# A change to a kernel

A Trainium2 kernel in Tile. Each change is traced through the code before it is run; then its result is given, and at the end why.

## The inputs

From the reference program:

~~~python
kernel_name = 'mk_decoder_preln_d2_seqx_r8_54b733'
~~~

The reference program's inputs, by name, type and shape:

~~~text
x: float32 [64, 64, 128]
ctx_1024: float32 [64, 64, 128]
mask_1x1xSxS2_bk0: bool [1, 1, 64, 64]
L0_attn_w_dw: float32 [128, 3]
L0_attn_w_pw: float32 [128, 128]
L0_attn_w_qkv: float32 [384, 128]
L0_attn_w_o: float32 [128, 128]
L0_attn_w_gate: float32 [128, 128]
L0_attn_b_gate: float32 [128]
L0_attn_ln_g: float32 [128]
L0_attn_ln_b: float32 [128]
L0_attn_w_moe_gate: float32 [4, 128]
L0_attn_w1: float32 [4, 512, 128]
L0_attn_b1: float32 [4, 512]
L0_attn_w2: float32 [4, 128, 512]
L0_attn_b2: float32 [4, 128]
L0_xattn_g1: float32 [128]
L0_xattn_b1: float32 [128]
L0_xattn_g2: float32 [128]
L0_xattn_b2: float32 [128]
L0_xattn_Wq: float32 [128, 1024]
L0_xattn_Wkv: float32 [128, 2048]
L0_xattn_Wout: float32 [1024, 128]
L0_ffn_router_w: float32 [8, 128]
L0_ffn_rg: float32 [8, 128, 512]
L0_ffn_ru: float32 [8, 128, 512]
L0_ffn_rd: float32 [8, 512, 128]
L0_ffn_sg: float32 [128, 1024]
L0_ffn_su: float32 [128, 1024]
L0_ffn_sd: float32 [1024, 128]
L1_attn_Wq: float32 [128, 128]
L1_attn_bq: float32 [128]
L1_attn_Wk: float32 [128, 128]
L1_attn_bk: float32 [128]
L1_attn_Wv: float32 [128, 128]
L1_attn_bv: float32 [128]
L1_attn_Wo: float32 [128, 128]
L1_attn_bo: float32 [128]
L1_xattn_Wq: float32 [128, 1024]
L1_xattn_Wk: float32 [128, 1024]
L1_xattn_Wv: float32 [128, 1024]
L1_xattn_Wo: float32 [1024, 128]
L1_xattn_rel_bias: float32 [16, 32]
L1_ffn_router_w: float32 [8, 128]
L1_ffn_router_b: float32 [8]
L1_ffn_expert_w: float32 [8, 128, 128]
L1_ffn_expert_b: float32 [8, 128]
~~~

## The kernel

This version passes the check below. Parts that the changes do not touch are left out, as marked.

~~~python
from contextlib import ExitStack
import concourse.bass as bass
import concourse.tile as tile
from concourse import mybir
from concourse._compat import with_exitstack
F32 = mybir.dt.float32
I32 = mybir.dt.int32
U8 = mybir.dt.uint8
AF = mybir.ActivationFunctionType
ALU = mybir.AluOpType
AX = mybir.AxisListType.X
PSUM = bass.MemoryType.PSUM
DRAM = bass.MemoryType.DRAM
P = 128
D = 128
S = 64
NB = 64
NTOK = NB * S
NG = 8
TG = 4
EPS = 1e-5
# ... lines 22 to 24 left out
E1 = 8
CAP = max(int(1.25 * NTOK / E1), 1)
NSLOT = E1 * CAP
C_ID, C_BT, C_ST, C_ONE = 0, 128, 256, 384
C_COS, C_SIN, C_CAUS, C_HM, C_BM = 512, 520, 528, 592, 608
C_REV, C_SLOT, C_TRASH, C_MHALF = 610, 618, 626, 658
C_N = 662
A_DW, A_LNG, A_LNB, A_MG, A_B1 = 0, 3, 4, 5, 9
A_PW, A_QK, A_V, A_O, A_G = 25, 153, 665, 793, 921
# ... lines 34 to 36 left out
R1_BV, R1_BO, R1_RB, R1_EB = 0, 128, 256, 264
R1_N = 1288
L_BQ, L_BK, L_RW, L_Q, L_K, L_V, L_O = 0, 1, 2, 10, 138, 266, 394
L_N = 522
@with_exitstack
def decoder(ctx: ExitStack, tc: tile.TileContext, io: dict, out: bass.AP):
    nc = tc.nc
    fixed = [False]
    def in_order(ins):
        return tc.keep_in_program_order(ins) if fixed[0] else ins
    def mm(*args, **kwargs):
# ... lines 48 to 53 stand in the diff
    def at(slot, place, f, *args):
        todo.setdefault((slot, place), []).append((f, args))
    def run_todo():
        fixed[0] = True
        for key in sorted(todo):
            for f, args in todo[key]:
                f(*args)
        fixed[0] = False
        todo.clear()
    const = ctx.enter_context(tc.tile_pool(name="const", bufs=1))
    resid = ctx.enter_context(tc.tile_pool(name="resid", bufs=1))
    dram = ctx.enter_context(tc.tile_pool(name="dram", bufs=1, space=DRAM))
    cst = const.tile([P, C_N], F32, tag="cst", name="cst")
    nc.sync.dma_start(out=cst, in_=io["cst"])
    ident = cst[:, C_ID : C_ID + P]
    ones = cst[:, C_ONE : C_ONE + P]
    ones_row = cst[0:1, C_ONE : C_ONE + P]
    x_in = io["x"].rearrange("(g i b) s d -> g (b s) i d", g=NG, i=TG)
    c_in = io["ctx"].rearrange("(g i b) s d -> g (b s) i d", g=NG, i=TG)
    o_out = out.rearrange("(g i b) s d -> g (b s) i d", g=NG, i=TG)
    xres = [resid.tile([P, TG, D], F32, tag=f"x{g}", name=f"x{g}") for g in range(NG)]
    sidx = resid.tile([P, NG * TG, 2], I32, tag="sidx", name="sidx")
    gidx = resid.tile([P, NG * TG, 2], I32, tag="gidx", name="gidx")
    wtop = resid.tile([P, NG * TG, 2], F32, tag="wtop", name="wtop")
    xg_dram = dram.tile([NSLOT, D], F32, tag="xg", name="xg_dram")
    y_dram = dram.tile([NSLOT + 1, D], F32, tag="yd", name="y_dram")
    banks = {}
    def psum_pool(stack, name, **bufs):
        assert sum(bufs.values()) == 8
        banks.update(bufs, pool=stack.enter_context(tc.tile_pool(name=name, bufs=2, space=PSUM)))
# ... lines 84 to 100 stand in the diff
        nc.vector.tensor_tensor(out=v2, in0=r, in1=r, op=ALU.mult)
# ... lines 102 to 114 stand in the diff
        return ap.unsqueeze(2).to_broadcast([ap.shape[0], ap.shape[1], n])
    def mid(ap, n):
        return ap.unsqueeze(1).to_broadcast([ap.shape[0], n, ap.shape[1]])
    def split_b(pt):
        return pt.rearrange("p i t -> p (i t)").rearrange("p (b t) -> p b t", b=8)
    def glu(dst, w_g, w_u, c, rhs, n, pool, nm):
        pg = psum("sc", [P, n], f"gg_{nm}")
        mm(pg, lhsT=w_g[:, c * P : (c + 1) * P], rhs=rhs, start=True, stop=True)
        pu = psum("mm", [P, n], f"gu_{nm}")
        mm(pu, lhsT=w_u[:, c * P : (c + 1) * P], rhs=rhs, start=True, stop=True)
        th = pool.tile([P, n], F32, tag="th", name=f"gth_{nm}")
        nc.scalar.activation(th, pg, AF.Tanh, scale=0.5)
# ... lines 127 to 144 stand in the diff
    wp1 = ctx.enter_context(tc.tile_pool(name="w1", bufs=1))
    layer0 = ctx.enter_context(ExitStack())
    wp0 = layer0.enter_context(tc.tile_pool(name="w0", bufs=1))
    pa = ExitStack()
    wpa = pa.enter_context(tc.tile_pool(name="w0a", bufs=1))
    nc.sync.dma_start(out=xres[0], in_=x_in[0])
    wa = wpa.tile([P, A_N], F32, tag="wa", name="wa")
    nc.sync.dma_start(out=wa, in_=io["wa"])
# ... lines 153 to 162 left out
    for g in range(1, NG):
        nc.sync.dma_start(out=xres[g], in_=x_in[g])
# ... lines 165 to 170 left out
    rwT = wp0.tile([P, E1], F32, tag="rwT", name="rwT")
# ... lines 172 to 178 left out
    wl = wp1.tile([P, L_N], F32, tag="wl", name="wl")
    nc.sync.dma_start(out=wl, in_=io["wl"])
    rows1 = wp1.tile([1, R1_EB], F32, tag="rows1", name="rows1")
    nc.sync.dma_start(out=rows1, in_=io["rows1"][:, 0:R1_EB])
    eb = wp1.tile([E1, D], F32, tag="eb", name="eb")
    nc.sync.dma_start(
        out=eb, in_=io["rows1"][0, R1_EB : R1_EB + E1 * D].rearrange("(e d) -> e d", d=D)
# ... lines 186 to 198 left out
    ew = wp1.tile([P, E1 * D], F32, tag="ew", name="ew")
    nc.sync.dma_start(out=ew, in_=io["ew"])
    with pa:
        psum_pool(pa, "psA", mm=2, sc=2, tp=1, av=1, ph=2)
        sm = pa.enter_context(tc.tile_pool(name="smA", bufs=2))
        fk = pa.enter_context(tc.tile_pool(name="fkA", bufs=2))
        wk = pa.enter_context(tc.tile_pool(name="wkA", bufs=2))
        big = pa.enter_context(tc.tile_pool(name="bigA", bufs=2))
        zero = big.tile([P, 512], F32, tag="hid", name="zero", bufs=3)
        nc.gpsimd.memset(zero, 0.0)
        for n in range(NSLOT // 512):
# ... lines 210 to 212 left out
        nc.sync.dma_start(out=y_dram[NSLOT : NSLOT + 1, :], in_=zero[0:1, 0:D])
        def once(shape, nm):
            return sm.tile(shape, F32, tag=nm, name=nm, bufs=1)
        bgh = once([P, 1], "bgh")
        nc.vector.tensor_scalar(bgh, bg, 0.5, None, ALU.mult)
        hm4 = once([P, 4], "hm4a")
        nc.vector.tensor_reduce(
            out=hm4, in_=cst[:, C_HM : C_HM + 16].rearrange("p (r c) -> p c r", c=4), axis=AX, op=ALU.add
        )
        bt = cst[:, C_BT : C_BT + P]
# ... lines 223 to 225 left out
        for k, col in enumerate((C_COS, C_SIN)):
            tab = once([P, 16, 8], f"tab{k}")
            nc.vector.tensor_copy(tab, mid(cst[:, col : col + 8], 16))
            pt = psum("tp", [P, P], f"rot{k}")
            nc.tensor.transpose(pt, tab.rearrange("p h d -> p (h d)"), ident)
            t = once([P, S], f"rot{k}")
            nc.vector.tensor_copy(t, pt[:, 0:S])
            rot.append(mid(t, 8))
        vz = []
        for n in range(2):
            v = big.tile([P, 8, 8, 2, 9], F32, tag=f"vz{n}", name=f"vza{n}", bufs=1)
            for u in range(2):
                for w in range(2):
                    rs = slice(S * u, S * u + S)
                    if u == w:
                        nc.gpsimd.memset(v[rs, :, :, w, 8:9], 1.0)
                    else:
                        nc.gpsimd.memset(v[rs, :, :, w, :], 0.0)
            vz.append(v)
# ... lines 245 to 247 left out
        def phi_rotated(x1T, k, nm):
            ts = []
            for w in range(2):
                pq = psum("mm", [P, 8, S], f"pq_{nm}{w}")
                col = A_QK + P * (2 * w + k)
                mm(flat(pq), lhsT=wa[:, col : col + P], rhs=flat(x1T), start=True, stop=True)
                t = wk.tile([P, 8, S], F32, tag=f"t{w}", name=f"t{w}_{nm}")
                nc.vector.tensor_tensor(out=t, in0=pq, in1=rot[w], op=ALU.mult)
                ts.append(t)
# ... lines 257 to 260 left out
            ph = fk.tile([P, 8, S], F32, tag=f"phi{k}", name=f"phi_{nm}")
            nc.vector.scalar_tensor_tensor(ph, z, 0.0, e, ALU.max, ALU.add)
            return ph
        def l0_attn(g):
            x4 = xres[g]
            mv = ln_stats(sm, x4, f"a{g}")
            r = inv_sqrt(sm, mv[:, :, 1], EPS, f"a{g}")
            h0 = fk.tile([P, TG, D], F32, tag="h0", name=f"h0_{g}")
            normalise(h0, x4, mv, r)
            pt = transpose4(h0, f"a{g}")
            hp = fk.tile([P, 8, S + 2], F32, tag="hp", name=f"hp_{g}")
            nc.gpsimd.memset(hp[:, :, 0:2], 0.0)
            nc.scalar.copy(
                hp[:, :, 2 : S + 2], split_b(pt)
            )
            y = fk.tile([P, 8, S], F32, tag="y", name=f"y_{g}")
            nc.vector.tensor_scalar(y, hp[:, :, 2 : S + 2], wa[:, A_DW + 2 : A_DW + 3], None, ALU.mult)
            for t in (1, 0):
                nc.vector.scalar_tensor_tensor(
                    y, hp[:, :, t : t + S], wa[:, A_DW + t : A_DW + t + 1], y, ALU.mult, ALU.add
# ... lines 281 to 283 left out
            x1T = fk.tile([P, 8, S], F32, tag="x1T", name=f"x1T_{g}")
# ... lines 285 to 288 left out
            qx = big.tile([P, 2, 2, 512], F32, tag="qx", name=f"qxa_{g}", bufs=1)
            for u in range(2):
                for e in range(2):
                    c = 2 * e + u
                    if u:
                        nc.vector.tensor_scalar(qx[:, u, e, :], flat(phq), hm4[:, c : c + 1], None, ALU.mult)
# ... lines 295 to 309 left out
            for u in range(2):
                rs = slice(S * u, S * u + S)
                nc.scalar.copy(v[rs, :, :, u, 0:8], pv[rs])
            yn = fk.tile([P, TG, 8, 2, 8], F32, tag="yn", name=f"yn_{g}")
            for hb in range(2):
                sT = []
                for rp in range(2):
                    psc = [psum("sc", [P, 4, 2, S], f"sc_{g}_{hb}_{rp}_{r}") for r in range(2)]
                    for n4 in range(4):
                        ts_ = slice((4 * hb + n4) * S, (4 * hb + n4 + 1) * S)
                        for r in range(2):
                            rs = slice(32 * (2 * rp + r), 32 * (2 * rp + r) + 32)
# ... lines 322 to 360 left out
            pt = transpose4(yn.rearrange("p i j u m -> p i (j u m)"), f"at{g}")
# ... lines 362 to 372 left out
            po = psum("mm", [P, 512], f"po_{g}")
# ... lines 374 to 382 left out
            mv = ln_stats(sm, x2, f"m{g}")
# ... lines 384 to 387 left out
            pt = transpose4(hn, f"m{g}")
            hT = fk.tile([P, TG, P], F32, tag="hT", name=f"hT_{g}")
# ... lines 390 to 392 left out
            pl = psum("mm", [P, TG, E0], f"pl_{g}")
# ... lines 394 to 406 left out
            pb = psum("mm", [P, TG, D], f"pb_{g}")
# ... lines 408 to 411 left out
        def l0_experts(g, hTf, gw):
            x4 = xres[g]
            for ex in range(E0):
                hid = big.tile([P, 4, 512], F32, tag="hid", name=f"hid_{g}_{ex}", bufs=3)
                for c in range(4):
                    ph = psum("ph", [P, 512], f"ph_{g}_{ex}_{c}")
                    mm(ph, lhsT=w1T[:, ex, c * P : (c + 1) * P], rhs=hTf, start=True, stop=True)
                    col = A_B1 + ex * 4 + c
# ... lines 420 to 438 left out
    with ExitStack() as pa:
        psum_pool(pa, "psX", mm=3, sc=2, tp=1, av=2)
        sm = pa.enter_context(tc.tile_pool(name="smX", bufs=2))
        io_p = pa.enter_context(tc.tile_pool(name="ioX", bufs=2))
        fk = pa.enter_context(tc.tile_pool(name="fkX", bufs=1))
        wk = pa.enter_context(tc.tile_pool(name="wkX", bufs=2))
        big = pa.enter_context(tc.tile_pool(name="bigX", bufs=1))
        wqk = big.tile([P, 16, D], F32, tag="wqk", name="wqk")
        wvo = big.tile([P, 16, D], F32, tag="wvo", name="wvo")
        def by_features(w, t, nm):
            for h in range(2):
                pt = transpose4(w[:, 512 * h : 512 * h + 512].rearrange("p (c d) -> p c d", d=P), f"w{nm}{h}")
# ... lines 451 to 460 left out
        for nm, dst, left, right in (("qk", wqk, wqT, wkT), ("vo", wvo, wvT, wout)):
# ... lines 462 to 484 left out
        def latent_rows(s):
            g, x4 = s.g, xres[s.g]
            mv = ln_stats(sm, x4, f"l{g}")
# ... lines 488 to 493 left out
        def context_rows(s):
            g = s.g
            mv = ln_stats(sm, s.cg, f"c{g}")
# ... lines 497 to 499 left out
        def keys_by_feature(s, k):
            if k:
                s.kvT = fk.tile([P, 8, 2, S], F32, tag="kvT", name=f"kvT_{s.g}", bufs=2)
            pt = transpose4(s.ll if k else s.cn, f"{'l' if k else 'c'}{s.g}")
# ... lines 504 to 510 left out
        def keys_by_row(s, h):
            if h == 0:
                s.kvN = fk.tile([P, 8, D], F32, tag="kvN", name=f"kvN_{s.g}", bufs=2)
            pt = transpose4(s.kvT[:, 4 * h : 4 * h + 4].rearrange("p b c t -> p b (c t)"), f"n{s.g}_{h}")
            nc.scalar.copy(s.kvN[:, 4 * h : 4 * h + 4, :], pt)
        def queries(s, hg, h):
# ... lines 517 to 545 left out
        def keys_first(s, b, hf):
            nm = f"{s.g}_{b}_{hf}"
            pt = transpose4(s.pr[b, hf], f"p{nm}")
            s.pT[hf] = wk.tile([P, 4, P], F32, tag="pT", name=f"pT_{nm}", bufs=2)
# ... lines 550 to 562 left out
        def output(s, i):
# ... lines 564 to 572 left out
            xt = xres[s.g][:, i, :]
            nc.vector.tensor_tensor(out=xt, in0=pz, in1=xt, op=ALU.add)
        def ffn_rows(s):
            g, x4 = s.g, xres[s.g]
            mv = ln_stats(sm, x4, f"f{g}")
            r = inv_sqrt(sm, mv[:, :, 1], EPS, f"f{g}")
            s.xf = io_p.tile([P, TG, D], F32, tag="xf", name=f"xf_{g}")
            normalise(s.xf, x4, mv, r)
            s.rr = inv_sqrt(sm, var_after(sm, mv[:, :, 1], r, f"f{g}"), EPS32, f"f2{g}")
        def ffn_features(s):
            pt = transpose4(s.xf, f"f{s.g}")
            s.xfT = fk.tile([P, TG, P], F32, tag="xfT", name=f"xfT_{s.g}", bufs=2)
            nc.scalar.copy(s.xfT, pt)
        def ffn_route(s):
            g = s.g
            ts_ = slice(TG * g, TG * g + TG)
            pl = psum("mm", [P, TG, E1], f"rl_{g}")
            for i in range(TG):
                mm(pl[:, i, :], lhsT=s.xfT[:, i, :], rhs=rwT, start=True, stop=True)
            lg = sm.tile([P, TG, E1], F32, tag="lg", name=f"lg_{g}")
            nc.vector.tensor_tensor(out=lg, in0=pl, in1=bcast(s.rr, E1), op=ALU.mult)
            e = exp_shifted(sm, lg, E1, f"f{g}")
            top = sm.tile([P, TG, 2], F32, tag="top", name=f"top_{g}")
            nc.vector.tensor_reduce(out=top[:, :, 0], in_=e, axis=AX, op=ALU.max)
            oh1 = first_max(sm, e, top[:, :, 0], E1, f"f1{g}")
            nc.vector.scalar_tensor_tensor(e, oh1, -2.0, e, ALU.mult, ALU.add)
            nc.vector.tensor_reduce(out=top[:, :, 1], in_=e, axis=AX, op=ALU.max)
            oh2 = first_max(sm, e, top[:, :, 1], E1, f"f2{g}")
            tot = sm.tile([P, TG], F32, tag="tot", name=f"tot_{g}")
            nc.vector.tensor_tensor(out=tot, in0=top[:, :, 0], in1=top[:, :, 1], op=ALU.add)
            nc.vector.reciprocal(tot, tot)
            nc.vector.tensor_scalar(tot, tot, 0.5, None, ALU.mult)
            nc.vector.tensor_tensor(out=wtop[:, ts_, :], in0=top, in1=bcast(tot, 2), op=ALU.mult)
            s.oh = (oh1, oh2)
            s.msk = sm.tile([P, TG, E1], F32, tag="msk", name=f"msk_{g}")
            nc.vector.tensor_tensor(out=s.msk, in0=oh1, in1=oh2, op=ALU.add)
            s.before = sm.tile([P, TG, E1], F32, tag="before", name=f"before_{g}")
            nc.vector.tensor_copy(s.before[:, 0, :], earlier[0])
            for i in range(TG - 1):
                nc.vector.tensor_tensor(
                    out=s.before[:, i + 1, :], in0=s.before[:, i, :], in1=s.msk[:, i, :], op=ALU.add
                )
            run = sm.tile([P, E1], F32, tag="run", name=f"run_{g}")
            nc.vector.tensor_tensor(out=run, in0=s.before[:, TG - 1, :], in1=s.msk[:, TG - 1, :], op=ALU.add)
            earlier[0] = run
        def ffn_places(s):
            g = s.g
            ts_ = slice(TG * g, TG * g + TG)
# ... lines 621 to 626 left out
            nc.vector.tensor_tensor(
                out=sl, in0=pp, in1=mid(cst[:, C_SLOT : C_SLOT + E1], TG), op=ALU.add
            )
            tr = cst[:, C_TRASH + TG * g : C_TRASH + TG * g + TG]
            nc.vector.tensor_tensor(out=sl, in0=sl, in1=bcast(tr, E1), op=ALU.subtract)
            nc.vector.tensor_tensor(out=sl, in0=sl, in1=kp, op=ALU.mult)
            for k, oh in enumerate(s.oh):
                nc.vector.tensor_tensor(out=oh, in0=oh, in1=sl, op=ALU.mult)
                si = sm.tile([P, TG], F32, tag="si", name=f"si_{g}_{k}")
                nc.vector.tensor_reduce(out=si, in_=oh, axis=AX, op=ALU.add)
                nc.vector.tensor_tensor(out=si, in0=si, in1=tr, op=ALU.add)
                nc.vector.tensor_copy(sidx[:, ts_, k], si)
                nc.vector.tensor_scalar(si, si, float(NSLOT), None, ALU.min)
                nc.vector.tensor_copy(gidx[:, ts_, k], si)
        def dispatch(s, i):
            for k in range(2):
                in_order(
                    nc.gpsimd.indirect_dma_start(
                        out=xg_dram[:, :],
                        out_offset=bass.IndirectOffsetOnAxis(ap=sidx[:, TG * s.g + i, k : k + 1], axis=0),
                        in_=s.xf[:, i, :],
                        in_offset=None,
                        bounds_check=NSLOT - 1,
                        oob_is_err=False,
                    )
                )
        def shared(s, c):
            if c % 4 == 0:
                s.hid[c // 4] = big.tile([P, 4, 512], F32, tag="hid", name=f"sh_{s.g}_{c // 4}", bufs=3)
# ... lines 656 to 662 left out
            nc.vector.scalar_tensor_tensor(th, th, 1.0, pg, ALU.add, ALU.mult)
            nc.vector.tensor_tensor(out=s.hid[c // 4][:, c % 4, :], in0=th, in1=pu, op=ALU.mult)
        def shared_out(s, i):
# ... lines 666 to 674 left out
            xt = xres[s.g][:, i, :]
            nc.vector.scalar_tensor_tensor(xt, pe, 0.5, xt, ALU.mult, ALU.add)
        (X_S0, X_Q0, X_T0, X_S1, X_G, X_T1, X_U0, X_Q1, X_U1, ONE_T, X_Z, ONE_M) = range(12)
        earlier = [run]
        for g in range(NG):
            s = Group()
# ... lines 681 to 685 left out
            at(t - 8, ONE_T, keys_by_feature, s, 1)
            at(t - 7, ONE_T, keys_by_feature, s, 0)
            at(t - 6, ONE_T, keys_by_row, s, 0)
            at(t - 5, ONE_T, keys_by_row, s, 1)
            for hg in range(2):
                for h in range(0, 16, 2):
                    at(t - 6 + 4 * hg + h // 4, X_Q1 if h % 4 else X_Q0, queries, s, hg, h)
            for b in range(8):
                for hf, (sc, tr, su_) in enumerate(((X_S0, X_T0, X_U0), (X_S1, X_T1, X_U1))):
                    at(t + b - 1, sc, scores, s, b, hf)
                    at(t + b, tr, keys_first, s, b, hf)
                    at(t + b, su_, sums, s, b, hf)
            for i in range(TG):
                at(t + 2 * i + 2, X_Z, output, s, i)
            at(t + 8, ONE_M, ffn_rows, s)
            at(t + 9, ONE_T, ffn_features, s)
            at(t + 10, ONE_M, ffn_route, s)
            at(t + 12, ONE_M, ffn_places, s)
            for i in range(TG):
                at(t + 13 + i, ONE_M, dispatch, s, i)
# ... lines 706 to 709 left out
    with ExitStack() as pb:
        psum_pool(pb, "psB", mm=2, sc=3, tp=1, av=2)
        wp = pb.enter_context(tc.tile_pool(name="wB", bufs=2))
        wk = pb.enter_context(tc.tile_pool(name="wkB", bufs=2))
        NT = CAP // P
        HC = CAP // 2
        for ex in range(E1):
            rg = wp.tile([P, 512], F32, tag="rg", name=f"rg_{ex}")
            nc.sync.dma_start(out=rg, in_=io["rg"][ex])
            ru = wp.tile([P, 512], F32, tag="ru", name=f"ru_{ex}")
            nc.scalar.dma_start(out=ru, in_=io["ru"][ex])
            rd = wp.tile([P, 4, D], F32, tag="rd", name=f"rd_{ex}")
            nc.sync.dma_start(out=rd, in_=io["rd"][ex].rearrange("(c p) h -> p c h", p=P))
            xe = wk.tile([P, NT, D], F32, tag="xe", name=f"xe_{ex}")
            rows_e = xg_dram[ex * CAP : (ex + 1) * CAP, :].rearrange("(i p) d -> p i d", p=P)
            nc.sync.dma_start(out=xe, in_=rows_e)
            xeT = wk.tile([P, NT, P], F32, tag="xeT", name=f"xeT_{ex}")
            pt = transpose4(xe, f"xe{ex}")
            nc.scalar.copy(xeT[:, 0:4, :], pt)
            pt = psum("tp", [P, P], f"pt_xe{ex}")
            nc.tensor.transpose(pt, xe[:, 4, :], ident)
            nc.scalar.copy(xeT[:, 4, :], pt)
            xeTf = xeT.rearrange("p i t -> p (i t)")
            hid = wk.tile([P, 4, CAP], F32, tag="hidB", name=f"hidB_{ex}")
            for c in range(4):
                for t in range(2):
                    ts_ = slice(t * HC, (t + 1) * HC)
                    glu(hid[:, c, ts_], rg, ru, c, xeTf[:, ts_], HC, wk, f"e{ex}_{c}_{t}")
            ye = wk.tile([P, NT, D], F32, tag="ye", name=f"ye_{ex}")
            for i in range(NT):
                py = psum("av", [P, D], f"py_{ex}_{i}")
# ... lines 741 to 748 left out
                nc.scalar.copy(ye[:, i, :], py)
            nc.scalar.dma_start(
                out=y_dram[ex * CAP : (ex + 1) * CAP, :].rearrange("(i p) d -> p i d", p=P), in_=ye
            )
    layer0.close()
    with ExitStack() as pc:
        psum_pool(pc, "psC", mm=2, sc=2, tp=1, av=2, py=1)
        sm = pc.enter_context(tc.tile_pool(name="smC", bufs=2))
        io_p = pc.enter_context(tc.tile_pool(name="ioC", bufs=2))
        fk = pc.enter_context(tc.tile_pool(name="fkC", bufs=2))
        wk = pc.enter_context(tc.tile_pool(name="wkC", bufs=2))
        big = pc.enter_context(tc.tile_pool(name="bigC", bufs=1))
        bq = wl[:, L_BQ : L_BQ + 1]
        bk = wl[:, L_BK : L_BK + 1]
        hm4 = sm.tile([P, 4], F32, tag="hm4", name="hm4", bufs=1)
        nc.vector.tensor_reduce(
            out=hm4, in_=cst[:, C_HM : C_HM + 16].rearrange("p (r c) -> p c r", c=4), axis=AX, op=ALU.add
        )
        bkm = sm.tile([P, 4], F32, tag="bkm", name="bkm", bufs=1)
        nc.vector.tensor_scalar(bkm, hm4, bk, None, ALU.mult)
        vz = []
        for n in range(2):
            v = big.tile([P, 8, 8, 2, 9], F32, tag=f"vz{n}", name=f"vz{n}")
            for u in range(2):
                for w in range(2):
                    rs = slice(S * u, S * u + S)
                    if u == w:
                        nc.gpsimd.memset(v[rs, :, :, w, 8:9], 1.0)
                    else:
                        nc.gpsimd.memset(v[rs, :, :, w, :], 0.0)
            vz.append(v)
        pbv = psum("mm", [P, P], "pbv")
        mm(pbv, lhsT=rows1[:, R1_BV : R1_BV + D], rhs=ones_row, start=True, stop=True)
        bvb = sm.tile([P, P], F32, tag="bvb", name="bvb", bufs=1)
        nc.scalar.copy(bvb, pbv)
        pbo = psum("mm", [P, D], "pbo")
        mm(pbo, lhsT=ones_row, rhs=rows1[:, R1_BO : R1_BO + D], start=True, stop=False)
        mm(pbo, lhsT=bvb, rhs=wl[:, L_O : L_O + P], start=False, stop=True)
        bob = sm.tile([P, D], F32, tag="bob", name="bob", bufs=1)
        nc.scalar.copy(bob, pbo)
# ... lines 789 to 793 left out
        pb = psum("mm", [P, 8, S], "relb")
        for k in range(S):
            for u in range(2):
                mm(
                    pb[S * u : S * u + S, :, k],
                    lhsT=onehot[:, S - 1 - k : 2 * S - 1 - k],
                    rhs=relb[:, u * 8 : u * 8 + 8],
                    start=True,
                    stop=True,
                )
        bn = big.tile([P, 8, S], F32, tag="bn", name="bn")
        nc.vector.scalar_tensor_tensor(bn, pb, 8.0, mid(mk, 8), ALU.mult, ALU.mult)
        nc.vector.tensor_scalar(mk, mk, 1.0, -NEG, ALU.subtract, ALU.mult)
        nc.vector.tensor_tensor(out=bn, in0=bn, in1=mid(mk, 8), op=ALU.add)
# ... lines 808 to 841 stand in the diff
            pr = wk.tile([P, 8, S], F32, tag="p", name=f"p_{nm}", bufs=6)
            nc.vector.tensor_tensor(
                out=pr, in0=psc.rearrange("p j k -> p (j k)").rearrange("p (a k) -> p a k", k=S), in1=bias, op=ALU.add
            )
            nmx = sm.tile([P, 8], F32, tag="nmx", name=f"nmx_{nm}", bufs=6)
            nc.vector.tensor_reduce(out=nmx, in_=pr, axis=AX, op=ALU.max, negate=True)
            nc.gpsimd.tensor_tensor(out=pr, in0=pr, in1=bcast(nmx, S), op=ALU.add)
            nc.scalar.activation(pr, pr, AF.Exp, scale=scale)
            if whole:
                rs = sm.tile([P, 8], F32, tag="rsum", name=f"rsum_{nm}", bufs=6)
                nc.vector.tensor_reduce(out=rs, in_=pr, axis=AX, op=ALU.add)
                nc.vector.reciprocal(rs, rs)
                nc.gpsimd.tensor_tensor(out=pr, in0=pr, in1=bcast(rs, S), op=ALU.mult)
            return pr
        def keys_first(pr, nm):
            pt = transpose4(pr.rearrange("p a k -> p (a k)").rearrange("p (j k) -> p j k", k=P), f"p{nm}")
# ... lines 858 to 864 stand in the diff
        def attn_features(s):
            s.hTa = by_feature(s.h, "a", s.g).rearrange("p i t -> p (i t)")
        def attn_qk(s):
            g = s.g
            pq = psum("mm", [P, 512], f"aq_{g}")
            mm(pq, lhsT=wl[:, L_Q : L_Q + P], rhs=s.hTa, start=True, stop=True)
            s.aq = fk.tile([P, 512], F32, tag="aqT", name=f"aqT_{g}")
# ... lines 872 to 878 stand in the diff
                else:
                    nc.scalar.activation(
                        s.kx[:, c, :], pk, AF.Identity, scale=hm4[:, c : c + 1], bias=bkm[:, c : c + 1]
                    )
        def attn_v(s):
            pv = psum("mm", [P, 8, 8, 8], f"av_{s.g}")
            wv = wl[:, L_V : L_V + P].rearrange("p (j u m) -> p u j m", u=2, m=8)
            for n in range(8):
# ... lines 887 to 895 left out
            for u in range(2):
                rs = slice(S * u, S * u + S)
                nc.scalar.copy(s.vz[rs, :, :, u, 0:8], pv[rs])
            s.y = fk.tile([P, TG, 8, 2, 8], F32, tag="ay", name=f"ay_{s.g}")
        def attn_scores(s, ip, rp):
            psc = [psum("sc", [P, 2, 4, S], f"asc_{s.g}_{ip}_{rp}_{r}") for r in range(2)]
            for i2 in range(2):
                for b in range(2):
                    n = 2 * (2 * ip + i2) + b
                    for r in range(2):
                        rs = slice(32 * (2 * rp + r), 32 * (2 * rp + r) + 32)
                        mm(
                            psc[r][S * b : S * b + S, i2],
                            lhsT=s.aq[rs, n * S : (n + 1) * S],
                            rhs=s.kx[rs, :, n * S : (n + 1) * S],
# ... lines 911 to 923 left out
        def attn_keys(s, ip, rp, r):
            s.apT.append(keys_first(s.apr[r], f"a{s.g}_{ip}_{rp}_{r}"))
        def attn_sums(s, ip, rp):
# ... lines 927 to 941 left out
            if rp == 1:
                rc = sm.tile([P, 2, 8, 2], F32, tag="arc", name=f"arc_{s.g}_{ip}")
                nc.vector.reciprocal(rc, py[:, :, :, :, 8])
                nc.vector.tensor_tensor(
# ... lines 946 to 948 left out
                    op=ALU.mult,
                )
        def attn_out_features(s):
            pt = transpose4(s.y.rearrange("p i j u d -> p i (j u d)"), f"ay{s.g}")
            s.yT = fk.tile([P, TG, P], F32, tag="yT", name=f"yT_{s.g}", bufs=1)
            nc.scalar.copy(s.yT, pt)
        def attn_out(s):
            po = psum("mm", [P, TG, D], f"apo_{s.g}")
            for i in range(TG):
                mm(po[:, i, :], lhsT=s.yT[:, i, :], rhs=wl[:, L_O : L_O + P], start=True, stop=True)
            nc.vector.tensor_tensor(out=xres[s.g], in0=po, in1=xres[s.g], op=ALU.add)
            s.h = ln_rows(s.g, "x")
        def cross_features(s):
            s.hTx = by_feature(s.h, "x", s.g).rearrange("p i t -> p (i t)")
        def cross_load(s):
            s.cT = io_p.tile([P, 512], F32, tag="cT", name=f"cT_{s.g}", bufs=3)
# ... lines 965 to 971 stand in the diff
                for j in range(2):
                    mm(
                        pq[:, j, :],
                        lhsT=w[:, (c + j) * P : (c + j + 1) * P],
                        rhs=src[:, 256 * hf : 256 * hf + 256],
                        start=True,
                        stop=True,
                    )
# ... lines 980 to 986 stand in the diff
                lhsT=s.cT[:, i * P : (i + 1) * P],
                rhs=xwv[:, 512 * j : 512 * j + 512],
                start=True,
                stop=True,
            )
            nc.scalar.copy(s.v[i][:, 8 * j : 8 * j + 8, :], pq)
        def cross_scores(s, i):
            qT, kT = s.proj["qT", i // 2], s.proj["kT", i // 2]
            psc = [psum("sc", [P, 4, P], f"xsc_{s.g}_{i}_{hh}") for hh in range(2)]
            for j in range(4):
                for b in range(2):
                    lo = (2 * (i % 2) + b) * S
                    for u in range(2):
                        for hh in range(2):
                            hs = slice(S * hh, S * hh + S)
                            mm(
                                psc[hh][S * u : S * u + S, j, b * S : (b + 1) * S],
                                lhsT=qT[hs, 4 * u + j, lo : lo + S],
                                rhs=kT[hs, 4 * u + j, lo : lo + S],
# ... lines 1006 to 1013 left out
        def cross_sums(s, i, hh):
            if hh == 0:
                s.pa = [psum("av", [P, 2, 2, 2, S], f"xav_{s.g}_{i}_{b}") for b in range(2)]
            for u in range(2):
                for jp in range(2):
                    for jj in range(2):
                        for b in range(2):
                            bs = slice(S * b, S * b + S)
# ... lines 1022 to 1028 left out
            if hh == 1:
                s.aoT = wk.tile([P, 8, 2, S], F32, tag="aoT", name=f"aoT_{s.g}_{i}", bufs=2)
                for b in range(2):
                    src = s.pa[b].rearrange("p u e c q -> p (u e c) q")
                    if b:
                        nc.scalar.copy(s.aoT[:, :, b, :], src)
                    else:
                        nc.vector.tensor_copy(s.aoT[:, :, b, :], src)
        def cross_out(s, i):
            x4 = xres[s.g]
            pz = psum("mm", [P, D], f"xz_{s.g}_{i}")
            for c in range(8):
                mm(
                    pz,
                    lhsT=s.aoT[:, c].rearrange("p b q -> p (b q)"),
                    rhs=xwo[:, c, :],
                    start=(c == 0),
# ... lines 1046 to 1114 stand in the diff
                at(t + j, A_T0, attn_keys, s, ip, rp, 0)
                at(t + j, A_T1, attn_keys, s, ip, rp, 1)
# ... lines 1117 to 1143 stand in the diff
    f = np.float32
    p = np.arange(P)
    c = np.zeros((P, C_N), f)
    c[:, C_ID : C_ID + P] = np.eye(P)
    same = (p[:, None] // S) == (p[None, :] // S)
    c[:, C_BT : C_BT + P] = (p[:, None] <= p[None, :]) & same
    c[:, C_ST : C_ST + P] = p[:, None] < p[None, :]
    c[:, C_ONE : C_ONE + P] = 1.0
    inv = f(1.0) / f(10000.0) ** (np.arange(0, 8, 2, dtype=f) / f(8))
    th = (p % S).astype(f)[:, None] * inv[None, :]
    c[:, C_COS : C_COS + 8] = np.repeat(np.cos(th), 2, axis=1)
# ... lines 1155 to 1159 left out
    c[:, C_REV : C_REV + 8] = 8 - np.arange(8)
    c[:, C_SLOT : C_SLOT + 8] = CAP * np.arange(8)
    c[:, C_TRASH : C_TRASH + 32] = NSLOT + P * np.arange(32)[None, :] + p[:, None]
    c[:, C_MHALF : C_MHALF + 4] = -0.5
# ... lines 1164 to 1167 left out
    oh = (np.arange(32)[:, None] == bucket[None, :]).astype(f)
    return c, oh
def kernel(**inputs):
# ... lines 1171 to 1177 left out
    cst, onehot = _constants()
# ... lines 1179 to 1181 left out
    wa = np.concatenate(
# ... lines 1183 to 1197 left out
        axis=1,
# ... lines 1199 to 1205 left out
    rows1 = np.concatenate(
        [a("L1_attn_bv"), a("L1_attn_bo"), a("L1_ffn_router_b"), a("L1_ffn_expert_b").reshape(-1)]
    )[None, :]
    wl = np.concatenate(
        [a("L1_attn_bq")[:, None], a("L1_attn_bk")[:, None], a("L1_ffn_router_w").T]
        + [a(f"L1_attn_{n}") for n in ("Wq", "Wk", "Wv", "Wo")],
        axis=1,
# ... lines 1213 to 1215 left out
    arrays = {
        "cst": cst,
# ... lines 1218 to 1224 left out
        "lnv": np.stack([a(f"L0_xattn_{n}") for n in ("g1", "b1", "g2", "b2")], axis=1),
# ... lines 1226 to 1235 left out
        "wl": wl,
        "rows1": rows1,
# ... lines 1238 to 1244 left out
        "ew": a("L1_ffn_expert_w").transpose(2, 0, 1).reshape(D, E1 * D),
# ... lines 1246 to 1248 left out
    for name, v in arrays.items():
        v = c(v)
        in_map[f"in_{name}"] = v
        io[name] = nc.dram_tensor(f"in_{name}", v.shape, mybir.dt.from_np(v.dtype), kind="ExternalInput").ap()
# ... lines 1253 to 1257 left out
~~~

## The check

Each version is built for the chip and then run in the instruction-level simulator with its race detector on. The run must end, and the outputs must be finite and agree with the reference within bounds. A version can fail by a data race, a semaphore race, a deadlock, NaN or inf, wrong values, a read of memory that it has not written, or a refusal by the build. The simulator fills memory that was never written with NaN and refuses most reads of bytes that still belong to an earlier tile. Tile gives a tile its slot at its first write; tiles of one tag take their slots in the order in which the code first writes them, while other ready work may be reordered; a deadlock over slots is found when the kernel is built. The race detector takes semaphore waits and drains, with what follows from them, as order. Queue order serves between TensorE's matmuls and transposes, except in the row-tile case below; on another engine it does not order a compute instruction's write after an earlier compute instruction's read, whatever the distance. It also counts as data races, when nothing orders them, two engines on one PSUM bank and 32-partition quadrant, reads included; two matmuls from different row tiles of one tiling mode into one bank and quadrant; and two Pool instructions in which different Q7 cores both read or both write the same 16 partitions, the cores being counted from each operand's start partition. A wait on an engine's compute instruction covers its earlier compute instructions. Most reads of SBUF or PSUM bytes last written under another tensor's name are refused, padding included.

## Change 1, to the kernel above

~~~diff
--- before.py
+++ after.py
@@ -48,6 +48,9 @@
         return in_order(nc.tensor.matmul(*args, **kwargs))
     def transpose(*args):
         return in_order(nc.tensor.transpose(*args))
+    def behind_all(engine):
+        last = next(i for i in reversed(nc.cur_bb.bb.instructions) if i.engine == engine)
+        return tc.issue_after(last)
     class Group:
         pass
     todo = {}
@@ -84,17 +87,19 @@
     def psum(tag, shape, name):
         return banks["pool"].tile(shape, F32, tag=tag, name=name, bufs=banks[tag])
     def ln_stats(pool, src, nm):
+        n = src.shape[1]
         st = pool.tile([P, TG, 6], F32, tag="st", name=f"st_{nm}")
-        mv = pool.tile([P, TG, 2], F32, tag="mv", name=f"mv_{nm}", bufs=4)
-        for i in range(TG):
+        mv = pool.tile([P, TG, 2], F32, tag="mv", name=f"mv_{nm}", bufs=4)[:, 0:n]
+        for i in range(n):
             nc.vector.bn_stats(out=st[:, i, :], in_=src[:, i, :])
             nc.vector.bn_aggr(out=mv[:, i, :], in_=st[:, i, :])
         return mv
     def inv_sqrt(pool, v, eps, nm):
-        ve = pool.tile([P, TG], F32, tag="ve", name=f"ve_{nm}")
+        n = v.shape[1]
+        ve = pool.tile([P, TG], F32, tag="ve", name=f"ve_{nm}")[:, 0:n]
         nc.vector.tensor_scalar(ve, v, eps, None, ALU.add)
-        r = pool.tile([P, TG], F32, tag="rs", name=f"rs_{nm}", bufs=6)
-        nc.gpsimd.tensor_tensor(out=r, in0=ve, in1=cst[:, C_MHALF : C_MHALF + TG], op=ALU.pow)
+        r = pool.tile([P, TG], F32, tag="rs", name=f"rs_{nm}", bufs=6)[:, 0:n]
+        nc.gpsimd.tensor_tensor(out=r, in0=ve, in1=cst[:, C_MHALF : C_MHALF + n], op=ALU.pow)
         return r
     def var_after(pool, v, r, nm):
         v2 = pool.tile([P, TG], F32, tag="v2", name=f"v2_{nm}")
@@ -102,13 +107,14 @@
         nc.vector.tensor_tensor(out=v2, in0=v2, in1=v, op=ALU.mult)
         return v2
     def normalise(dst, src, mv, r):
-        for i in range(TG):
+        for i in range(src.shape[1]):
             nc.vector.tensor_scalar(
                 dst[:, i, :], src[:, i, :], mv[:, i, 0:1], r[:, i : i + 1], ALU.subtract, ALU.mult
             )
     def transpose4(src, nm):
-        pt = psum("tp", [P, TG, P], f"pt_{nm}")
-        for i in range(TG):
+        n = min(src.shape[1], TG)
+        pt = psum("tp", [P, TG, P], f"pt_{nm}")[:, 0:n]
+        for i in range(n):
             transpose(pt[:, i, :], src[:, i, :], ident)
         return pt
     def bcast(ap, n):
@@ -127,18 +133,20 @@
         nc.vector.scalar_tensor_tensor(th, th, 1.0, pg, ALU.add, ALU.mult)
         nc.vector.tensor_tensor(out=dst, in0=th, in1=pu, op=ALU.mult)
     def first_max(pool, e, mx, n, nm):
-        eq = pool.tile([P, TG, n], F32, tag="fm_eq", name=f"eq_{nm}")
+        t = e.shape[1]
+        eq = pool.tile([P, TG, n], F32, tag="fm_eq", name=f"eq_{nm}")[:, 0:t]
         nc.vector.tensor_tensor(out=eq, in0=e, in1=bcast(mx, n), op=ALU.is_equal)
-        nc.vector.tensor_tensor(out=eq, in0=eq, in1=mid(cst[:, C_REV : C_REV + n], TG), op=ALU.mult)
-        m2 = pool.tile([P, TG], F32, tag="fm_m2", name=f"m2_{nm}")
+        nc.vector.tensor_tensor(out=eq, in0=eq, in1=mid(cst[:, C_REV : C_REV + n], t), op=ALU.mult)
+        m2 = pool.tile([P, TG], F32, tag="fm_m2", name=f"m2_{nm}")[:, 0:t]
         nc.vector.tensor_reduce(out=m2, in_=eq, axis=AX, op=ALU.max)
-        oh = pool.tile([P, TG, n], F32, tag="fm_oh", name=f"oh_{nm}", bufs=4)
+        oh = pool.tile([P, TG, n], F32, tag="fm_oh", name=f"oh_{nm}", bufs=4)[:, 0:t]
         nc.vector.tensor_tensor(out=oh, in0=eq, in1=bcast(m2, n), op=ALU.is_equal)
         return oh
     def exp_shifted(pool, lg, n, nm):
-        mx = pool.tile([P, TG], F32, tag="es_mx", name=f"mx_{nm}")
+        t = lg.shape[1]
+        mx = pool.tile([P, TG], F32, tag="es_mx", name=f"mx_{nm}")[:, 0:t]
         nc.vector.tensor_reduce(out=mx, in_=lg, axis=AX, op=ALU.max)
-        e = pool.tile([P, TG, n], F32, tag="es_e", name=f"e_{nm}")
+        e = pool.tile([P, TG, n], F32, tag="es_e", name=f"e_{nm}")[:, 0:t]
         nc.vector.tensor_tensor(out=e, in0=lg, in1=bcast(mx, n), op=ALU.subtract)
         nc.scalar.activation(e, e, AF.Exp)
         return e
@@ -808,34 +816,34 @@
         caus = mid(cst[:, C_CAUS : C_CAUS + S], 8)
         def fetch(s, i):
             s.yk[i] = []
-            for k in range(2):
-                yk = io_p.tile([P, D], F32, tag="yk", name=f"yk_{s.g}_{i}_{k}", bufs=12)
-                ins = nc.gpsimd.indirect_dma_start(
-                    out=yk,
-                    out_offset=None,
-                    in_=y_dram[:, :],
-                    in_offset=bass.IndirectOffsetOnAxis(ap=gidx[:, TG * s.g + i, k : k + 1], axis=0),
-                    bounds_check=NSLOT,
-                    oob_is_err=False,
-                )
-                in_order(ins)
-                s.yk[i].append(yk)
+            with behind_all(mybir.EngineType.Pool):
+                for k in range(2):
+                    yk = io_p.tile([P, D], F32, tag="yk", name=f"yk_{s.g}_{i}_{k}", bufs=10)
+                    nc.gpsimd.indirect_dma_start(
+                        out=yk,
+                        out_offset=None,
+                        in_=y_dram[:, :],
+                        in_offset=bass.IndirectOffsetOnAxis(ap=gidx[:, TG * s.g + i, k : k + 1], axis=0),
+                        bounds_check=NSLOT,
+                        oob_is_err=False,
+                    )
+                    s.yk[i].append(yk)
         def combine(s, i):
             x4 = xres[s.g]
             for k in range(2):
                 nc.vector.scalar_tensor_tensor(
                     x4[:, i, :], s.yk[i][k], wtop[:, TG * s.g + i, k : k + 1], x4[:, i, :], ALU.mult, ALU.add
                 )
-        def ln_rows(g, nm):
-            x4 = xres[g]
-            mv = ln_stats(sm, x4, f"{nm}{g}")
-            r = inv_sqrt(sm, mv[:, :, 1], EPS, f"{nm}{g}")
-            h = fk.tile([P, TG, D], F32, tag=f"h{nm}", name=f"h_{nm}{g}", bufs=1)
+        def ln_rows(g, nm, i=0, n=TG):
+            x4 = xres[g][:, i : i + n, :]
+            mv = ln_stats(sm, x4, f"{nm}{g}{i}")
+            r = inv_sqrt(sm, mv[:, :, 1], EPS, f"{nm}{g}{i}")
+            h = fk.tile([P, TG, D], F32, tag=f"h{nm}", name=f"h_{nm}{g}{i}", bufs=1)[:, 0:n]
             normalise(h, x4, mv, r)
             return h
-        def by_feature(h, nm, g):
-            pt = transpose4(h, f"{nm}{g}")
-            hT = fk.tile([P, TG, P], F32, tag=f"hT{nm}", name=f"hT_{nm}{g}")
+        def by_feature(h, nm, g, i=0):
+            pt = transpose4(h, f"{nm}{g}{i}")
+            hT = fk.tile([P, TG, P], F32, tag=f"hT{nm}", name=f"hT_{nm}{g}{i}", bufs=3 if nm == "e" else 2)[:, 0 : h.shape[1]]
             nc.scalar.copy(hT, pt)
             return hT
         def soft(psc, bias, scale, nm, whole=False):
@@ -858,7 +866,10 @@
             pT = wk.tile([P, 4, P], F32, tag="pT", name=f"pT_{nm}", bufs=4)
             nc.scalar.copy(pT, pt)
             return pT
-        (A_SC, X_V0, X_T0, X_V1, X_T1, X_SC, X_A0, X_A1, ONE_T, PR_0, ONE_M, F_0, A_T0, X_O, F_1, A_T1, PR_1, A_AV) = range(18)
+        (
+            A_SC, X_V0, X_T0, X_V1, X_T1, PR_0, X_A0, X_A1, X_SC, ONE_T,
+            F_0, A_T0, X_O, ONE_M, F_1, A_T1, PR_1, A_AV, ONE_T2,
+        ) = range(19)
         def attn_rows(s):
             s.h = ln_rows(s.g, "a")
             nc.gpsimd.tensor_tensor(out=xres[s.g], in0=xres[s.g], in1=mid(bob, TG), op=ALU.add)
@@ -872,7 +883,7 @@
             nc.scalar.activation(s.aq, pq, AF.Identity, scale=1.0, bias=bq)
             pk = psum("mm", [P, 512], f"ak_{g}")
             mm(pk, lhsT=wl[:, L_K : L_K + P], rhs=s.hTa, start=True, stop=True)
-            s.kx = big.tile([P, 4, 512], F32, tag="kx", name=f"kx_{g}", bufs=2)
+            s.kx = big.tile([P, 4, 512], F32, tag="kx", name=f"kx_{g}", bufs=1)
             for c in range(4):
                 if c == 3:
                     nc.vector.tensor_scalar(s.kx[:, c, :], pk, bk, hm4[:, c : c + 1], ALU.add, ALU.mult)
@@ -965,7 +976,9 @@
             nc.sync.dma_start(out=s.cT, in_=io["ctxT"][:, s.g * 512 : (s.g + 1) * 512])
         def project(s, nm, hf, c4):
             if c4 == 0:
-                s.proj[nm, hf] = big.tile([P, 8, 256], F32, tag=nm, name=f"{nm}_{s.g}_{hf}", bufs=2)
+                s.proj[nm, hf] = big.tile(
+                    [P, 8, 256], F32, tag=nm, name=f"{nm}_{s.g}_{hf}", bufs=4 if nm == "kT" else 2
+                )
             w, src = (xwk, s.cT) if nm == "kT" else (xwq, s.hTx)
             for c in (4 * c4, 4 * c4 + 2):
                 pq = psum("mm", [P, 2, 256], f"x{nm}_{s.g}_{hf}_{c}")
@@ -980,7 +993,7 @@
                 nc.scalar.copy(s.proj[nm, hf][:, c : c + 2, :], pq)
         def cross_v(s, i, j):
             if j == 0:
-                s.v[i] = big.tile([P, 16, S], F32, tag="v", name=f"v_{s.g}_{i}", bufs=2)
+                s.v[i] = big.tile([P, 16, S], F32, tag="v", name=f"v_{s.g}_{i}", bufs=5)
             pq = psum("mm", [P, 8, S], f"xv_{s.g}_{i}_{j}")
             mm(
                 pq.rearrange("p h d -> p (h d)"),
@@ -1046,69 +1059,65 @@
                     stop=(c == 7),
                 )
             nc.vector.tensor_tensor(out=x4[:, i, :], in0=pz, in1=x4[:, i, :], op=ALU.add)
-            if i == TG - 1:
-                s.h = ln_rows(s.g, "e")
-        def ffn_features(s):
-            s.hTe = by_feature(s.h, "e", s.g)
-        def ffn_route(s):
-            g, hT = s.g, s.hTe
-            pl = psum("mm", [P, TG, E1], f"el_{g}")
-            mm(pl, lhsT=ones_row, rhs=mid(rows1[:, R1_RB : R1_RB + E1], TG), start=True, stop=False)
-            for i in range(TG):
-                mm(pl[:, i, :], lhsT=hT[:, i, :], rhs=wl[:, L_RW : L_RW + E1], start=False, stop=(i == TG - 1))
+        def ffn_rows(f):
+            f.h = ln_rows(f.g, "e", f.i, f.n)
+        def ffn_features(f):
+            f.hTe = by_feature(f.h, "e", f.g, f.i)
+        def ffn_route(f):
+            g, hT, n = f"{f.g}{f.i}", f.hTe, f.n
+            pl = psum("mm", [P, TG, E1], f"el_{g}")[:, 0:n]
+            mm(pl, lhsT=ones_row, rhs=mid(rows1[:, R1_RB : R1_RB + E1], n), start=True, stop=False)
+            for i in range(n):
+                mm(pl[:, i, :], lhsT=hT[:, i, :], rhs=wl[:, L_RW : L_RW + E1], start=False, stop=(i == n - 1))
             e = exp_shifted(sm, pl, E1, f"e{g}")
-            top = sm.tile([P, TG], F32, tag="etop", name=f"etop_{g}")
+            top = sm.tile([P, TG], F32, tag="etop", name=f"etop_{g}")[:, 0:n]
             nc.vector.tensor_reduce(out=top, in_=e, axis=AX, op=ALU.max)
             oh = first_max(sm, e, top, E1, f"e{g}")
-            tot = sm.tile([P, TG], F32, tag="etot", name=f"etot_{g}")
+            tot = sm.tile([P, TG], F32, tag="etot", name=f"etot_{g}")[:, 0:n]
             nc.vector.tensor_reduce(out=tot, in_=e, axis=AX, op=ALU.add)
             nc.vector.reciprocal(tot, tot)
             nc.vector.tensor_tensor(out=tot, in0=tot, in1=top, op=ALU.mult)
             nc.vector.tensor_tensor(out=oh, in0=oh, in1=bcast(tot, E1), op=ALU.mult)
-            s.oh = oh
-        def ffn_shares(s):
-            po = psum("tp", [E1, TG, P], f"oht_{s.g}")
-            for i in range(TG):
-                transpose(po[:, i, :], s.oh[:, i, :], ident)
-            s.ohT = sm.tile([E1, TG, P], F32, tag="ohT", name=f"ohT_{s.g}")
-            nc.scalar.copy(s.ohT, po)
-        def ffn_bias(s):
-            pb = psum("mm", [P, TG, D], f"eb_{s.g}")
-            for i in range(TG):
-                mm(pb[:, i, :], lhsT=s.ohT[:, i, :], rhs=eb, start=True, stop=True)
-            nc.vector.tensor_tensor(out=xres[s.g], in0=pb, in1=xres[s.g], op=ALU.add)
-        def ffn_experts(s, i, j):
-            x4 = xres[s.g]
-            pe = psum("av", [P, 4, D], f"ey_{s.g}_{i}_{j}")
+            f.oh = oh
+        def ffn_shares(f):
+            po = psum("tp", [E1, TG, P], f"oht_{f.g}_{f.i}")[:, 0 : f.n]
+            for i in range(f.n):
+                transpose(po[:, i, :], f.oh[:, i, :], ident)
+            f.ohT = sm.tile([E1, TG, P], F32, tag="ohT", name=f"ohT_{f.g}_{f.i}")[:, 0 : f.n]
+            nc.scalar.copy(f.ohT, po)
+        def ffn_bias(f):
+            pb = psum("mm", [P, TG, D], f"eb_{f.g}_{f.i}")[:, 0 : f.n]
+            for i in range(f.n):
+                mm(pb[:, i, :], lhsT=f.ohT[:, i, :], rhs=eb, start=True, stop=True)
+            x4 = xres[f.g][:, f.i : f.i + f.n, :]
+            nc.vector.tensor_tensor(out=x4, in0=pb, in1=x4, op=ALU.add)
+        def ffn_experts(f, i, j):
+            xt = xres[f.g][:, f.i + i, :]
+            pe = psum("av", [P, 4, D], f"ey_{f.g}_{f.i}_{i}_{j}")
             mm(
                 pe.rearrange("p e d -> p (e d)"),
-                lhsT=s.hTe[:, i, :],
+                lhsT=f.hTe[:, i, :],
                 rhs=ew[:, 512 * j : 512 * j + 512],
                 start=True,
                 stop=True,
             )
             for ex in range(4):
-                nc.vector.scalar_tensor_tensor(
-                    x4[:, i, :],
-                    pe[:, ex, :],
-                    s.oh[:, i, 4 * j + ex : 4 * j + ex + 1],
-                    x4[:, i, :],
-                    ALU.mult,
-                    ALU.add,
-                )
-            if i == TG - 1 and j == 1:
-                nc.sync.dma_start(out=o_out[s.g], in_=x4)
+                col = 4 * j + ex
+                nc.vector.scalar_tensor_tensor(xt, pe[:, ex, :], f.oh[:, i, col : col + 1], xt, ALU.mult, ALU.add)
+            if i == f.n - 1 and j == 1:
+                ts_ = slice(f.i, f.i + f.n)
+                nc.sync.dma_start(out=o_out[f.g][:, ts_, :], in_=xres[f.g][:, ts_, :])
         for g in range(NG):
             s = Group()
             s.g, s.proj, s.v, s.xpr, s.xpT, s.yk = g, {}, {}, {}, {}, {}
             t = TG * g
             for i in range(TG):
-                at(t - 7 + i, PR_1, fetch, s, i)
-                at(t - 6 + i, A_AV, combine, s, i)
-            at(t - 2, A_AV, attn_rows, s)
-            at(t - 1, ONE_T, attn_features, s)
-            at(t - 1, F_0, attn_qk, s)
-            at(t - 1, A_T1, attn_v, s)
+                at(t - 8 + i, PR_1, fetch, s, i)
+                at(t - 7 + i, A_AV, combine, s, i)
+            at(t - 3, A_AV, attn_rows, s)
+            at(t - 2, ONE_T2, attn_features, s)
+            at(t - 1, ONE_M, attn_qk, s)
+            at(t - 1, PR_1 + 0.5, attn_v, s)
             for j in range(4):
                 ip, rp = j // 2, j % 2
                 at(t + j, A_SC, attn_scores, s, ip, rp)
@@ -1117,27 +1126,52 @@
                 at(t + j, A_AV, attn_sums, s, ip, rp)
             at(t + 4, ONE_T, attn_out_features, s)
             at(t + 4, ONE_M, attn_out, s)
-            at(t + 2, A_SC, cross_load, s)
             at(t + 5, ONE_T, cross_features, s)
-            for k, (nm, hf) in enumerate((("kT", 0), ("qT", 0), ("kT", 1), ("qT", 1))):
-                for c4, place in enumerate((PR_0, PR_1)):
-                    at(t + 4 + k, place, project, s, nm, hf, c4)
+            if g == 0:
+                at(-9, A_SC, cross_load, s)
+                keys = [(-1, PR_0), (-1, PR_1), (0, PR_0), (0, PR_1)]
+            elif g == 1:
+                at(-4, A_SC, cross_load, s)
+                keys = [(1, PR_0), (1, PR_1), (2, PR_0), (2, PR_1)]
+            else:
+                at(t + 1, A_SC, cross_load, s)
+                keys = [(t + 4, PR_0), (t + 4, PR_1), (t + 5, PR_0), (t + 6, PR_1)]
+            queries = [(t + 5, PR_1), (t + 6, PR_0), (t + 7, PR_0), (t + 7, PR_1)]
+            for nm, places in (("kT", keys), ("qT", queries)):
+                for k, (slot, place) in enumerate(places):
+                    at(slot, place, project, s, nm, k // 2, k % 2)
             for i in range(TG):
-                at(t + 6 + i, X_V0, cross_v, s, i, 0)
-                at(t + 6 + i, X_V1, cross_v, s, i, 1)
+                tv = i if g == 0 else t + 6 + i
+                at(tv, X_V0, cross_v, s, i, 0)
+                at(tv, X_V1, cross_v, s, i, 1)
                 at(t + 6 + i, X_SC, cross_scores, s, i)
                 at(t + 7 + i, X_T0, cross_keys, s, i, 0)
                 at(t + 7 + i, X_T1, cross_keys, s, i, 1)
                 at(t + 7 + i, X_A0, cross_sums, s, i, 0)
                 at(t + 7 + i, X_A1, cross_sums, s, i, 1)
                 at(t + 7 + i, X_O, cross_out, s, i)
-            at(t + 11, ONE_T, ffn_features, s)
-            at(t + 11, ONE_M, ffn_route, s)
-            at(t + 12, ONE_T, ffn_shares, s)
-            at(t + 12, ONE_M, ffn_bias, s)
-            for i in range(TG):
-                at(t + 12 + i, F_0, ffn_experts, s, i, 0)
-                at(t + 12 + i, F_1, ffn_experts, s, i, 1)
+            if g < NG - 1:
+                f = Group()
+                f.g, f.i, f.n = g, 0, TG
+                at(t + 10, X_O, ffn_rows, f)
+                at(t + 11, ONE_T, ffn_features, f)
+                at(t + 11, ONE_M, ffn_route, f)
+                at(t + 11, ONE_T2, ffn_shares, f)
+                at(t + 12, ONE_M, ffn_bias, f)
+                for i in range(TG):
+                    at(t + 12 + i, F_0, ffn_experts, f, i, 0)
+                    at(t + 12 + i, F_1, ffn_experts, f, i, 1)
+            else:
+                for i in range(TG):
+                    f = Group()
+                    f.g, f.i, f.n = g, i, 1
+                    at(t + 7 + i, X_O, ffn_rows, f)
+                    at(t + 8 + i, ONE_T, ffn_features, f)
+                    at(t + 8 + i, ONE_M, ffn_route, f)
+                    at(t + 8 + i, ONE_T2, ffn_shares, f)
+                    at(t + 9 + i, A_SC, ffn_bias, f)
+                    at(t + 9 + i, F_0, ffn_experts, f, 0, 0)
+                    at(t + 9 + i, F_1, ffn_experts, f, 0, 1)
         run_todo()
 def _constants():
     import numpy as np
~~~

### Trace

1. The diff in order.
- `behind_all` is new: it finds the last Pool instruction of the block and opens `tc.issue_after(last)`.
- `ln_stats`, `inv_sqrt`, `normalise`, `transpose4`, `first_max` and `exp_shifted` take n from their input and slice full-size tiles to n.
- `fetch` swaps `in_order` for `behind_all`; `yk` goes from 12 to 10 buffers.
- `ln_rows` and `by_feature` take a tile range; `hTe` goes to 3 buffers.
- Places are renumbered 0 to 18. `kx` goes 2→1, `kT` 2→4, `v` 2→5.
- The FFN functions take a piece `f`. Group 7 runs as four one-tile pieces, and its output DMA is sliced.
- Slots of fetch, attention, context load, keys, queries and v move. Group 0's and group 1's keys and group 0's v come early.

2. `behind_all`. Could `next(...)` find nothing? `nc.gpsimd.memset` on `vz` precedes it in the trace, so a Pool instruction exists. The edge runs from new fetches to an older instruction, so it cannot close a cycle by itself. Data order remains Tile's: `yk` is written by the DMA and read by `combine`.

3. `yk`, 10 buffers. `fetch` i is at (t-8+i, 16) and `combine` i at (t-7+i, 17). In slot t-7, fetch 1 comes before combine 0, so four tiles are live. The groups follow one another without overlap, so four is the maximum.

4. Sliced helpers at n=4 and n=1. `ve` is written over `[:, 0:n]` and read over the same; `C_MHALF + n` matches it. `xe` has 5 tiles, and `n = min(src.shape[1], TG)` keeps 4, with the fifth transposed separately as before. At n=1, `mx` is [P,1], `bcast` gives [P,1,8], and `eq`, `m2` and `oh` are written before use over that slice. No unwritten column is read. The Pool `pow` stays in SBUF.

5. Router at n=1: `pl` is [P,1,8]. The ones-row matmul has start=True over all 8 columns and one start=False matmul follows with stop=True. The Trainium skill's PSUM page says the first matmul of a group clears the written bits and later ones add; no other group shares this bank, since each tile has its own.

6. `kx` with one buffer: group g writes at (t-1, 13). The preceding group's last scores are at (t-1, 0), earlier on the in-order PE trace. The next group writes at t+3, place 13, after t+3's scores at 0. One suffices.

7. Attention chain. The last combine is at t-4, rows at (t-3, 17), features at (t-2, 18), qk at (t-1, 13), v at (t-1, 16.5), scores from t. `attn_v` precedes the other group's sums at (t-1, 17). `ay` has fk's two buffers: the old one is read at place 9 of the next slot, so two are live. Lines choosing `s.vz` are left out; two zeroed tiles exist and Tile orders accesses on either.

8. `cT`, 3 buffers. Loads come at -9, -4, 9, 13, 17 and so on. Last v reads: g0 at slot 3, g1 at 13, g2 at 17. At slot 13, g1, g2 and g3 are live: three. At 17, g2, g3 and g4: three. Is the new load first in slot 17, before g2's final `cross_v` at place 3? Yes, but g1 has been freed since 13, so the load needs no wait on later work.

9. `kT`, 4 buffers. g0's halves are first written at -1 and 0, g1's at 1 and 2: four live. g0's are last read by scores at 7 and 9. g2's first write is at slot 12, so two are free. Each half is complete before its scores: for g≥2, half 1 ends at (t+6, 16) and is read at (t+8, 8).

10. `qT`, 2 buffers. Half 0 spans (t+5, 16) to (t+7, 8); half 1 spans (t+7, 5) to (t+9, 8). Next group's half 0 is at (t+9, 16). Half 0 is complete at (t+6, 5) before scores at (t+6, 8). `hTx` is ready at (t+5, 9), before place 16.

11. `v`, 5 buffers. g0 holds four from slots 0 to 3; sums read them at 7 to 10. At slot 10, g0's tile 3 and g1's tile 0 are live. Five is ample.

12. FFN tail. g6: `hTe` lives from (35, 9) to (39, 14). g7's pieces live from (36, 9) to (37, 14), (37, 9) to (38, 14), and so on. At (38, 9), g6, piece 1 and piece 2 are live: three. Would fixed rotation give piece 2 the slot of g6 and block the PE? Slots come from a free pool, and piece 0's is free after (37, 14). `he` alternates: features at place 9, the next rows at 12. `fm_oh` peaks at three of four; `ohT` is written at 18 and read in the next slot.

13. Values of the tail. `cross_out` and `ffn_rows` share the key place 12, with `cross_out` appended first. Bias and expert sums commute on `xres`. For n=1, `i == f.n - 1 and j == 1` fires at every piece's last add, after bias at place 0. The output slices cover 0 to 3 once.

14. PSUM. `s.pa` holds both `av` banks from X_A0 (6) to X_A1 (7); no `av` user lies between. `p` peaks at four of six tiles, `pT` at two of four.

15. Reused names: `queries` becomes a list, but the earlier schedule stored the function itself as an argument. `f` is a fresh Group per piece.

16. Space in phase C, bytes per partition. Constants and residents 2648+16384+768=19800. w1 printed 2088+1056+512+4096=7752, plus weights left out, about 16900 if four are 1024 wide. big 2048+9216+8192+32768+16384+20480=89088. fk 6144+8192+6144+4096+4096+2048=30720. wk 28672. io 6144+5120=11264. sm about 7500, with `ohT` 4096. The sum is near 211700 against about 208 KiB. Some terms are left out, so the total cannot be closed exactly; the printed lines show no overflow.

17. Weighing. No tag holds more live tiles than buffers, every early read has its writer before it, and Tile orders the data. The riskiest new access is group 7's third `hTe` tile, closed by `bufs=3 if nm == "e"` and piece 0's release at (37, 14). The remaining risk is space, within about 1.3 KB. Forecast: it should pass.

Verdict before the run: it passes the check (chance of passing: 80 in 100).

### Result

The version passed the check.

## Why change 1 passed

A near version deadlocked:

~~~text
DeadlockException: Deadlock detected!
Tile hT_e71_19799 (needed by I-19800, InstTensorCopy from kernel.py::847) is waiting for a slot of tag 'hTe' of pool 'fkC' (bufs=2); all of that tag's slots are held by hT_e60_19427, hT_e70_19616.
If the tiles on a line above must be live at the same time, raise bufs= for their tag or give some of them another tag.
  line 1288, in kernel: with tile.TileContext(nc) as tc:
~~~

From that version to this one:

~~~diff
--- before.py
+++ after.py
@@ -844,5 +844,5 @@
         def by_feature(h, nm, g, i=0):
             pt = transpose4(h, f"{nm}{g}{i}")
-            hT = fk.tile([P, TG, P], F32, tag=f"hT{nm}", name=f"hT_{nm}{g}{i}")[:, 0 : h.shape[1]]
+            hT = fk.tile([P, TG, P], F32, tag=f"hT{nm}", name=f"hT_{nm}{g}{i}", bufs=3 if nm == "e" else 2)[:, 0 : h.shape[1]]
             nc.scalar.copy(hT, pt)
             return hT
~~~

The easiest place to break is group 7's tail. Group 6's `hT_e60` is written at (35, 9) and last read by `ffn_experts` at (39, 14). Piece 0's tile `hT_e70` runs from (36, 9) to (37, 14). Piece 1 writes its own at (37, 9), so three `hTe` tiles are live there. Three are live again at (38, 9) and (39, 9), and never four. The line `bufs=3 if nm == "e" else 2` gives exactly three slots.

The near version left the tag at the pool's two. Its message names `hT_e71` waiting while `hT_e60` and `hT_e70` hold both slots. Likely cycle: `ffn_route` of piece 1, at (37, 13), reads that tile. `mm` is wrapped in `in_order`, so the matmul stands before piece 0's expert matmul at (37, 14) that would free `hT_e70`. That matmul waits behind it, and the copy waits for that matmul. `hT_e60` is freed only at (39, 14).

The rule comes from the code and the message: a tag needs as many slots as tiles live together when the last read that would free an older one is held behind an instruction that needs the new tile, here by the kept program order of the matmuls. The deadlock was found while building, so no program existed to reach a chip.

The trace in hindsight. The forecast was right. Step 12 decided it, by counting three live `hTe` tiles against `bufs=3 if nm == "e"`. Its count at (38, 9) is true, but three are already live at (37, 9), with piece 1; that is the tile the near version stuck on, while step 17 points to "group 7's third `hTe` tile".

Step 3 is false: "The groups follow one another without overlap". The next group's `fetch` 0 is at (t-4, 16), before this group's `combine` 3 at (t-4, 17). The maximum is still four.

Step 7 is false on `ay`: "so two are live". `attn_v` only makes the tile; its first write is in `attn_sums`, at (t+1, 17), and the old one was last read at (t, 9), so one is live.

Step 9 is false: "so two are free". At (12, 5) three are, since group 1's half 0 was last read at (11, 8).

Steps 14 and 16 rest partly on left-out lines or estimates. The pass settles the space doubt of step 16.

To carry over. When a change splits the last group into staggered one-tile pieces, recount each shared tag's live tiles where the pieces overlap the still-open earlier group, starting with the second piece. Compare that peak with `bufs`, taking the kept program order of the matmuls into account.
